# Embedding lookups, a feature-interaction contraction and a three-layer MLP for 2048 rows

A Trainium2 kernel in raw Bass, and a series of changes to it. Each change is traced through the code, then its result is given.

Seven small tables are cut into 64 chunks of 125 rows. For each half of the batch, the vector engine compares `ids_h` with row numbers into the ring `onehot`, the tensor engine multiplies each slot by the bf16 `parts` into one of two `look_ps` banks, and `take_rows` sums the parts into `e_all`; the other tables arrive by indirect DMA. The first half is looked up before the main loop, and the second half is spread over the first steps of the loop over eight groups, in which values are spread, transposed, multiplied with x0 in `prod`, contracted with `coef` and passed through three layers. Engines are ordered by semaphores alone: `onehot_ready` and `onehot_used` guard the ring, `looked_up` guards the banks, and matmuls complete in program order. Preparation buffers such as `table_sb` are views of `prod`, which the main loop later overwrites.

## The inputs

The reference program's inputs, by name, type and shape:

~~~text
dense_ctx: float32 [2048, 16]
ids: int32 [2048, 16]
tbl_0: float32 [12500, 16]
tbl_1: float32 [1250, 16]
tbl_2: float32 [1000, 16]
tbl_3: float32 [1250, 16]
tbl_4: float32 [12500, 16]
tbl_5: float32 [125000, 16]
tbl_6: float32 [125000, 16]
tbl_7: float32 [125000, 16]
tbl_8: float32 [1250, 16]
tbl_9: float32 [1000, 16]
tbl_10: float32 [12500, 16]
tbl_11: float32 [1000, 16]
tbl_12: float32 [1250, 16]
tbl_13: float32 [12500, 16]
tbl_14: float32 [1250, 16]
tbl_15: float32 [1250, 16]
r_x0: float32 [2048, 39, 16]
W_top1: float32 [272, 512]
b_top1: float32 [512]
W_top2: float32 [512, 256]
b_top2: float32 [256]
W_top3: float32 [256, 1]
L0_rec_w: float32 [16, 16, 16]
L0_rec_alpha: float32 [624, 16]
L0_rec_hv: float32 [16, 16, 1]
~~~

## The kernel

This version passes the check below.

~~~python
from contextlib import ExitStack
import numpy as np
import concourse.bass as bass
from concourse import mybir
F32 = mybir.dt.float32
F32R = mybir.dt.float32r
F16 = mybir.dt.float16
BF16 = mybir.dt.bfloat16
I32 = mybir.dt.int32
ALU = mybir.AluOpType
ACT = mybir.ActivationFunctionType
AX_X = mybir.AxisListType.X
P = 128
VOCAB = [12500, 1250, 1000, 1250, 12500, 125000, 125000, 125000, 1250, 1000, 12500, 1000, 1250, 12500, 1250, 1250]
B, F, H, D, K = 2048, 39, 16, 16, 16
S = len(VOCAB)
E = S * D
REP = F
BLOCK = S * D
J = 8
ONE_HOT = [2, 9, 11, 1, 3, 8, 12]
GATHERED = [s for s in range(S) if s not in ONE_HOT]
RC = 125
CHUNKS = [VOCAB[s] // RC for s in ONE_HOT]
CHUNK0 = [sum(CHUNKS[:n]) for n in range(len(ONE_HOT))]
NCHUNK = sum(CHUNKS)
PARTS = 3
TILES = B // P
HALF = B // 2
HT = HALF // P
GB = 256
TPG = GB // P
SLOTS = 7
GROUPS = B // GB
HP = H // 2
F8 = -(-F // 8)
FM = 32
MC = J // 2
NC = MC + 1
EXW = MC * P + P
XLP = (NC + 1) // 2
N1, N2 = 512, 256
DC = 16
def first_value(f):
    return BLOCK * f // REP
def spread_runs():
    runs = []
    for lo, hi in ((0, FM), (FM, F)):
        for odd in (0, 1):
            fs = list(range(lo + odd, hi, 2))
            while fs:
                n = 1
                while n < len(fs) and first_value(fs[n]) == first_value(fs[0]) + 13 * n:
                    n += 1
                n -= n > 1 and first_value(fs[n - 1]) + J > E
                width = min(J, E - first_value(fs[0]))
                runs.append((fs[0], n, first_value(fs[0]), width))
                fs = fs[n:]
    return runs
RUNS = spread_runs()
NSMALL = len(ONE_HOT)
LOOKUPS = [(n, c) for n in range(NSMALL) for c in range(CHUNKS[n])]
LATE_STEPS = 12
def late_lookups(step):
    if not 0 <= step < LATE_STEPS:
        return range(0)
    return range(NCHUNK * step // LATE_STEPS, NCHUNK * (step + 1) // LATE_STEPS)
def shape_constants():
    e = np.arange(F * BLOCK).reshape(F, D, D)
    first = np.array([first_value(f) for f in range(F)])[:, None, None, None]
    slot = (e[:, :, None, :] // REP) == first + np.arange(J)[None, None, :, None]
    slot_mask = np.zeros((F8 * 8, D, P), np.float32)
    slot_mask[0:F] = slot.reshape(F, D, P)
    slot_mask = slot_mask.reshape(F8, P, P).transpose(1, 0, 2).reshape(P, F8 * P)
    slot_block = (np.arange(P)[:, None] // D == np.arange(J)[None]).astype(np.float32)
    rows = np.arange(P)
    half = np.stack([rows // FM % 2 == 0, rows // FM % 2 == 1, rows // 64 == 0, rows // 64 == 1], 1)
    table_row = np.concatenate([np.arange(P)[:, None] * c + np.arange(c) for c in CHUNKS], 1)
    return slot_mask, np.concatenate([slot_block, half, table_row], 1).astype(np.float32)
def dlrm_tower(nc, ids, ids_t, small_tables, tables, x0_g, dense_t, alpha, w_hv, w1z, w1d, w2, b2, w3,
               slot_mask, masks, y):
    with ExitStack() as ctx:
        def sb(name, shape, dt=F32):
            return ctx.enter_context(nc.sbuf_tensor(name, shape, dt))
        def sem(name):
            return ctx.enter_context(nc.semaphore(name))
        ident = sb("ident", [P, P])
        ids_sb = sb("ids_sb", [P, TILES, S], I32)
        e_all = sb("e_all", [P, TILES * E])
        spread = sb("spread", [P, 2, TPG, EXW])
        xl = sb("xl", [P, 2, NC, GB])
        x0_main = sb("x0_main", [P, 2, HP, GB])
        x0_last = sb("x0_last", [P, 2, HP, GB])
        prod = sb("prod", [P, NC, HP, GB])
        coef = sb("coef", [P, NC, HP, 2 * K])
        z_sb = sb("z_sb", [P, 2, 2, GB])
        h1_sb = sb("h1_sb", [P, N1 // P, GB])
        h2_sb = sb("h2_sb", [P, N2 // P, GB])
        y_sb = sb("y_sb", [P, GROUPS, GB // 4])
        dense_sb = sb("dense_sb", [P, B], F32R)
        w1z_sb = sb("w1z_sb", [P, 2, N1])
        w1d_sb = sb("w1d_sb", [P, N1], F32R)
        w2_sb = sb("w2_sb", [P, N1 // P, N2])
        b2_sb = sb("b2_sb", [P, N2 // P])
        w3_sb = sb("w3_sb", [P, N2 // P])
        masks_sb = sb("masks_sb", [P, J + 4 + NCHUNK])
        block_sb, half_sb, row_sb = masks_sb[:, 0:J], masks_sb[:, J:J + 4], masks_sb[0:RC, J + 4:J + 4 + NCHUNK]
        parts = sb("parts", [RC, NCHUNK, PARTS, D], BF16)
        ids_h = sb("ids_h", [RC, NSMALL, B], F16)
        onehot = sb("onehot", [RC, SLOTS, HALF], BF16)
        alpha_sb = sb("alpha_sb", [P, F8, K])
        w_hv_sb = sb("w_hv_sb", [P, K * H + K])
        wh_sb = sb("wh_sb", [P, K, H])
        bsum_sb = sb("bsum_sb", [P, F + 1, K])
        arena = prod[:, :, :, :].rearrange("p c h b -> p (c h b)")
        at = [0]
        def early(n):
            at[0] += n
            assert at[0] <= NC * HP * GB
            return arena[:, at[0] - n:at[0]]
        mask_sb = early(F8 * P)
        alpha_block = early(F8 * 8 * K).rearrange("p (c f k) -> p c f k", c=F8, f=8)
        wblock = early(K * J * H).rearrange("p (k j h) -> p k j h", k=K, j=J)
        blast = early(K * 2 * 8 * J).rearrange("p (k h f j) -> p k h f j", k=K, h=2, j=J)
        table_sb = early(NCHUNK * D)[0:RC, :].rearrange("p (c d) -> p c d", d=D)
        rest_sb = early(NCHUNK * D)[0:RC, :].rearrange("p (c d) -> p c d", d=D)
        ids_i = early(2 * HALF)[0:RC, :].bitcast(I32).rearrange("p (a b) -> p a b", a=2)
        dense_f = [spread[:, a, :, :].rearrange("p t c -> p (t c)")[:, 0:HALF] for a in range(2)]
        w1d_f = z_sb[:, 0, :, :].rearrange("p a b -> p (a b)")
        bank = [ctx.enter_context(nc.psum_tensor(f"bank{i}", [P, 512], F32)) for i in range(8)]
        z_ps = bank[0:2]
        t_ps = bank[2:4]
        h1_ps = bank[4:6]
        h2_ps = h1_ps[1]
        y_ps = h1_ps[0]
        look_ps = bank[6:8]
        b_ps, c_ps, c4_ps = bank[0:2], bank[2], bank[3]
        prep_in = sem("prep_in")
        masks_in = sem("masks_in")
        coef_in = sem("coef_in")
        table_in = sem("table_in")
        mlp_in = sem("mlp_in")
        pads_done = sem("pads_done")
        dense_in = sem("dense_in")
        dense_zeroed = sem("dense_zeroed")
        dense_high = sem("dense_high")
        dense_low = sem("dense_low")
        ident_done = sem("ident_done")
        ids_in = sem("ids_in")
        staged = [sem(f"staged{i}") for i in range(2)]
        ids_ready = sem("ids_ready")
        wh_done = sem("wh_done")
        alpha_spread = sem("alpha_spread")
        bsum_done = sem("bsum_done")
        bsum_copied = sem("bsum_copied")
        lhs_done = sem("lhs_done")
        c_done = sem("c_done")
        coef_done = sem("coef_done")
        split_step = sem("split_step")
        onehot_ready = sem("onehot_ready")
        onehot_used = sem("onehot_used")
        looked_up = sem("looked_up")
        gathered = [sem(f"gathered{i}") for i in range(2)]
        x0_in = [sem(f"x0_in{i}") for i in range(2)]
        spread_ready = sem("spread_ready")
        transposed = sem("transposed")
        xl_ready = sem("xl_ready")
        product_ready = sem("product_ready")
        contracted = sem("contracted")
        z_ready = sem("z_ready")
        h1_summed = sem("h1_summed")
        h1_ready = sem("h1_ready")
        h2_summed = sem("h2_summed")
        h2_ready = sem("h2_ready")
        y_summed = sem("y_summed")
        y_ready = sem("y_ready")
        stored = sem("stored")
        PREP_LOADS, MLP_LOADS, X0_LOADS, DENSE_LOADS = 2, 4, 4, 12
        block = ctx.enter_context(nc.Block())
        @block.sync
        def _(sp):
            sp.dma_start(masks_sb[:, :], masks).then_inc(masks_in, 16)
            sp.dma_start(alpha_sb[:, :, :], alpha.rearrange("(c p) k -> p c k", p=P)).then_inc(prep_in, 16)
            sp.dma_start(mask_sb, slot_mask).then_inc(prep_in, 16)
            sp.dma_start(w_hv_sb[:, :], w_hv.unsqueeze(0).broadcast_to([J, D, K * H + K])).then_inc(coef_in, 16)
            sp.dma_start(table_sb, small_tables.rearrange("p (c d) -> p c d", d=D)).then_inc(table_in, 16)
            sp.wait_ge(dense_zeroed, 3)
            for q in range(4):
                rows = slice(32 * q, 32 * q + DC + 1)
                for a in range(2):
                    sp.dma_start(dense_f[a][rows, :], dense_t[:, a * HALF:(a + 1) * HALF]).then_inc(dense_in, 16)
                sp.dma_start(w1d_f[rows, :], w1d).then_inc(dense_in, 16)
            def load_x0(g, p):
                if g >= 2:
                    sp.wait_ge(product_ready, NC * (g - 1))
                mine = x0_g[g:g + 1]
                for j in range(2):
                    sp.dma_start(x0_main[64 * j:64 * j + 2 * FM, p, :, :],
                                 mine[0, :, 0:FM, :]).then_inc(x0_in[p], 16)
                for odd in range(2):
                    sp.dma_start(x0_last[64 * odd:64 * odd + 64, p, :, :],
                                 mine[0, odd, FM:FM + 8, :].unsqueeze(1).broadcast_to(
                                     [8, J, HP * GB])).then_inc(x0_in[p], 16)
            load_x0(0, 0)
            load_x0(1, 1)
            sp.dma_start(w1z_sb[:, :, :], w1z.rearrange("(a p) n -> p a n", p=P)).then_inc(mlp_in, 16)
            sp.dma_start(w2_sb[:, :, :], w2.rearrange("(a p) n -> p a n", p=P)).then_inc(mlp_in, 16)
            sp.dma_start(w3_sb[:, :], w3.rearrange("(a p) n -> p (a n)", p=P),
                         allow_slow_non_contiguous=True).then_inc(mlp_in, 16)
            for g in range(2, GROUPS):
                load_x0(g, g % 2)
            sp.wait_ge(y_ready, GROUPS)
            sp.dma_start(y.rearrange("(g q b) a -> q g (b a)", g=GROUPS, q=4), y_sb[0:97:32, :, :]).then_inc(stored, 16)
            sp.wait_ge(stored, 16)
        @block.gpsimd
        def _(pool):
            pool.dma_start(ids_sb[:, :, :], ids.rearrange("(t p) s -> p t s", p=P)).then_inc(ids_in, 16)
            pool.memset(ident[:, :], 0.0).then_inc(ident_done, 1)
            pool.wait_ge(ident_done, 1)
            pool.affine_select(out=ident[:, :], in_=ident[:, :], compare_op=ALU.not_equal, fill=1.0, base=0,
                               pattern=[[-1, P]], channel_multiplier=1).then_inc(ident_done, 1)
            pool.wait_ge(ids_in, 16)
            per_group = 16 * TPG * len(GATHERED)
            for g in range(GROUPS):
                if g >= 2:
                    pool.wait_ge(gathered[g % 2], per_group * (g // 2))
                for t in range(g * TPG, (g + 1) * TPG):
                    for s in GATHERED:
                        pool.indirect_dma_start(
                            out=e_all[:, t * E + s * D:t * E + (s + 1) * D], out_offset=None,
                            in_=tables[s], in_offset=bass.IndirectOffsetOnAxis(ap=ids_sb[:, t, s:s + 1], axis=0),
                        ).then_inc(gathered[g % 2], 16)
        @block.scalar
        def _(act):
            def stage_ids(i):
                n, a = i % NSMALL, i // NSMALL
                act.dma_start(ids_i[:, i % 2, :], ids_t[n:n + 1, a * HALF:(a + 1) * HALF].broadcast_to(
                    [RC, HALF])).then_inc(staged[i % 2], 16)
            def cast_ids(i):
                n, a = i % NSMALL, i // NSMALL
                act.wait_ge(staged[i % 2], 16 * (i // 2 + 1))
                act.activation(ids_h[:, n, a * HALF:(a + 1) * HALF], ids_i[:, i % 2, :], ACT.Copy).then_inc(ids_ready, 1)
                if i + 2 < 2 * NSMALL:
                    act.wait_ge(ids_ready, i + 1)
                    stage_ids(i + 2)
            stage_ids(0)
            stage_ids(1)
            act.dma_start(b2_sb[:, :], b2.rearrange("(a p) -> p a", p=P), allow_slow_non_contiguous=True).then_inc(mlp_in, 16)
            for i in range(NSMALL):
                cast_ids(i)
            act.wait_ge(dense_in, 16 * DENSE_LOADS)
            for a in range(2):
                act.activation(dense_sb[:, a * HALF:(a + 1) * HALF], dense_f[a], ACT.Copy).then_inc(dense_high, 1)
            act.activation(w1d_sb[:, :], w1d_f, ACT.Copy).then_inc(dense_high, 1)
            for i in range(NSMALL, 2 * NSMALL):
                cast_ids(i)
            def spread_group(g, p):
                act.wait_ge(gathered[p], 16 * TPG * len(GATHERED) * (g // 2 + 1))
                act.wait_ge(looked_up, NSMALL * (g // (GROUPS // 2) + 1))
                last = None
                for f0, count, i0, width in RUNS:
                    for odd in range(2):
                        src = window(g, i0, count, width)
                        if f0 < FM:
                            dst = spread[:, p, :, 0:MC * P].rearrange("p t (j h f) -> p t j h f", j=J, h=2)[
                                :, :, 0:width, odd, f0:f0 + 2 * count - 1:2]
                        else:
                            dst = spread[:, p, :, MC * P:EXW].rearrange("p t (h f j) -> p t h f j", h=2, f=8)[
                                :, :, odd, f0 - FM:f0 - FM + 2 * count - 1:2, 0:width].rearrange("p t f j -> p t j f")
                        last = act.activation(dst, src, ACT.Copy)
                last.then_inc(spread_ready, 1)
            def window(g, i0, count, width):
                first = e_all[:, g * TPG * E + i0:g * TPG * E + i0 + 1]
                return bass.AP(first.tensor, first.offset, [list(first.ap[0]), [E, TPG], [1, width], [13, count]])
            def copy_xl(g, p):
                for i in range(XLP):
                    act.wait_ge(transposed, XLP * g + (i + 1))
                    n = min(2, NC - 2 * i)
                    act.activation(xl[:, p, 2 * i:2 * i + n, :],
                                   t_ps[(p + i) % 2][:, 0:n * GB].rearrange("p (a b) -> p a b", a=n),
                                   ACT.Copy).then_inc(xl_ready, 1)
            def relu1(m):
                for i in range(2):
                    act.wait_ge(h1_summed, 2 * m + (i + 1))
                    act.activation(h1_sb[:, 2 * i:2 * i + 2, :],
                                   h1_ps[i][:, :].rearrange("p (a b) -> p a b", a=2), ACT.Relu).then_inc(h1_ready, 1)
            def relu2(m):
                act.wait_ge(h2_summed, m + 1)
                for a in range(2):
                    act.activation(h2_sb[:, a, :], h2_ps[:, a * GB:(a + 1) * GB], ACT.Relu,
                                   bias=b2_sb[:, a:a + 1]).then_inc(h2_ready, 1)
            def copy_y(m):
                act.wait_ge(y_summed, m + 1)
                act.activation(y_sb[:, m, :], y_ps[:, 0:GB // 4], ACT.Copy).then_inc(y_ready, 1)
            def copy_z(g, p):
                act.wait_ge(contracted, NC * (g + 1))
                act.activation(z_sb[:, p, :, :], z_ps[p][:, :].rearrange("p (a b) -> p a b", a=2),
                               ACT.Copy).then_inc(z_ready, 1)
            act.wait_ge(pads_done, 1)
            act.wait_ge(mlp_in, 16 * MLP_LOADS)
            spread_group(0, 0)
            copy_xl(0, 0)
            spread_group(1, 1)
            for g in range(GROUPS):
                p = g % 2
                if g < GROUPS - 1:
                    copy_xl(g + 1, 1 - p)
                if g > 0:
                    relu1(g - 1)
                if g < GROUPS - 2:
                    spread_group(g + 2, p)
                if g > 0:
                    relu2(g - 1)
                    copy_y(g - 1)
                copy_z(g, p)
            relu1(GROUPS - 1)
            relu2(GROUPS - 1)
            copy_y(GROUPS - 1)
        @block.vector
        def _(dve):
            for a in range(2):
                dve.memset(dense_f[a], 0.0).then_inc(dense_zeroed, 1)
            dve.memset(w1d_f, 0.0).then_inc(dense_zeroed, 1)
            def split_dense():
                dve.wait_ge(dense_high, 3)
                for a in range(2):
                    cols = slice(a * HALF, (a + 1) * HALF)
                    dve.tensor_tensor(dense_sb[64:P, cols], dense_f[a][64:P, :], dense_sb[64:P, cols],
                                      ALU.subtract).then_inc(dense_low, 1)
                for q in (32, 96):
                    dve.tensor_tensor(w1d_sb[q:q + 32, :], w1d_f[q:q + 32, :], w1d_sb[q:q + 32, :],
                                      ALU.subtract).then_inc(dense_low, 1)
                dve.wait_ge(dense_low, 4)
                pads = spread[:, :, :, MC * P:EXW].rearrange("p a t (h c) -> p (a t) h c", h=2)
                dve.memset(pads[:, :, :, (F - FM) * J - 1:64], 0.0).then_inc(pads_done, 1)
            def split_tables():
                dve.wait_ge(table_in, 16)
                dve.tensor_copy(parts[:, :, 0, :], table_sb).then_inc(split_step, 1)
                dve.wait_ge(split_step, 1)
                dve.tensor_tensor(rest_sb, table_sb, parts[:, :, 0, :], ALU.subtract).then_inc(split_step, 1)
                dve.wait_ge(split_step, 2)
                dve.tensor_copy(parts[:, :, 1, :], rest_sb).then_inc(split_step, 1)
                dve.wait_ge(split_step, 3)
                dve.tensor_tensor(parts[:, :, 2, :], rest_sb, parts[:, :, 1, :], ALU.subtract).then_inc(split_step, 1)
            def spread_alpha():
                dve.wait_ge(prep_in, 16 * PREP_LOADS)
                dve.tensor_tensor(alpha_block, alpha_sb[:, :, :].unsqueeze(2).broadcast_to([P, F8, 8, K]),
                                  block_sb.unsqueeze(1).unsqueeze(3).broadcast_to([P, F8, 8, K]),
                                  ALU.mult).then_inc(alpha_spread, 1)
            def coef_operands():
                dve.wait_ge(coef_in, 16)
                dve.tensor_tensor(wh_sb[:, :, :], w_hv_sb[:, 0:K * H].rearrange("p (k h) -> p k h", k=K),
                                  w_hv_sb[:, K * H:].unsqueeze(2).broadcast_to([P, K, H]), ALU.mult).then_inc(wh_done, 1)
                dve.wait_ge(wh_done, 1)
                dve.tensor_tensor(wblock, wh_sb[:, :, :].unsqueeze(2).broadcast_to([P, K, J, H]),
                                  block_sb.unsqueeze(1).unsqueeze(3).broadcast_to([P, K, J, H]),
                                  ALU.mult).then_inc(lhs_done, 1)
                dve.wait_ge(bsum_done, 1)
                dve.tensor_copy(bsum_sb[:, 0:FM, :],
                                b_ps[0][:, :].rearrange("p (f k) -> p f k", k=K)).then_inc(bsum_copied, 1)
                dve.tensor_copy(bsum_sb[:, FM:FM + 8, :],
                                b_ps[1][:, 0:8 * K].rearrange("p (f k) -> p f k", k=K)).then_inc(bsum_copied, 1)
                dve.wait_ge(bsum_copied, 2)
                for h in range(2):
                    dve.tensor_tensor(
                        blast[:, :, h, :, :], bsum_sb[:, FM:FM + 8, :].rearrange("p f k -> p k f").unsqueeze(3).broadcast_to([P, K, 8, J]),
                        block_sb.unsqueeze(1).unsqueeze(2).broadcast_to([P, K, 8, J]), ALU.mult).then_inc(lhs_done, 1)
            def copy_coef():
                dve.wait_ge(c_done, 1)
                for h in range(2):
                    dve.tensor_scalar(
                        coef[:, 0:MC, :, h * K:(h + 1) * K].rearrange("p c a k -> p (c a) k"),
                        c_ps[:, :].rearrange("p (k c) -> p c k", k=K), half_sb[:, h:h + 1], None,
                        ALU.mult).then_inc(coef_done, 1)
                    dve.tensor_scalar(
                        coef[:, MC, :, h * K:(h + 1) * K],
                        c4_ps[:, 0:K * H].rearrange("p (k a h) -> p h a k", k=K, h=2)[:, h], half_sb[:, 2 + h:3 + h], None,
                        ALU.mult).then_inc(coef_done, 1)
            def make_onehot(a, i):
                n, c = LOOKUPS[i]
                at = a * NCHUNK + i
                if at >= SLOTS:
                    dve.wait_ge(onehot_used, at - SLOTS + 1)
                if c == 0:
                    dve.wait_ge(ids_ready, a * NSMALL + n + 1)
                dve.tensor_scalar(onehot[:, at % SLOTS, :], ids_h[:, n, a * HALF:(a + 1) * HALF],
                                  row_sb[:, i:i + 1], None, ALU.is_equal).then_inc(onehot_ready, 1)
            def take_rows(a, n):
                dve.wait_ge(onehot_used, a * NCHUNK + CHUNK0[n] + CHUNKS[n])
                s = ONE_HOT[n]
                dve.tensor_reduce(
                    e_all[:, :].rearrange("p (t i) -> p t i", i=E)[:, a * HT:(a + 1) * HT, s * D:(s + 1) * D],
                    look_ps[(a * NSMALL + n) % 2][:, 0:HT * PARTS * D].rearrange("p (t c d) -> p t d c", t=HT, c=PARTS),
                    AX_X, ALU.add).then_inc(looked_up, 1)
            def lookup_step(a, i):
                make_onehot(a, i)
                n, c = LOOKUPS[i]
                if n > 0 and c == 5:
                    take_rows(a, n - 1)
            dve.wait_ge(masks_in, 16)
            spread_alpha()
            coef_operands()
            split_tables()
            for i, (n, c) in enumerate(LOOKUPS):
                lookup_step(0, i)
                if (n, c) == (1, CHUNKS[1] - 1):
                    copy_coef()
                if (n, c) == (3, CHUNKS[3] - 1):
                    split_dense()
            take_rows(0, NSMALL - 1)
            for g in range(GROUPS):
                p = g % 2
                dve.wait_ge(x0_in[p], 16 * X0_LOADS * (g // 2 + 1))
                for c in range(NC):
                    dve.wait_ge(xl_ready, XLP * g + (c // 2 + 1))
                    if g > 0:
                        dve.wait_ge(contracted, NC * (g - 1) + (c + 1))
                    x0 = x0_main if c < MC else x0_last
                    dve.tensor_tensor(prod[:, c, :, :], x0[:, p, :, :],
                                      xl[:, p, c, :].unsqueeze(1).broadcast_to([P, HP, GB]),
                                      ALU.mult).then_inc(product_ready, 1)
                    for i in late_lookups(NC * g + c - 1):
                        lookup_step(1, i)
                    if NC * g + c == LATE_STEPS:
                        take_rows(1, NSMALL - 1)
        @block.tensor
        def _(pe):
            def sum_alpha():
                pe.wait_ge(prep_in, 16 * PREP_LOADS)
                pe.wait_ge(alpha_spread, 1)
                for c in range(F8):
                    last = pe.matmul(b_ps[c // 4][:, c % 4 * P:(c % 4 + 1) * P], mask_sb[:, c * P:(c + 1) * P],
                                     alpha_block[:, c, :, :].rearrange("p f k -> p (f k)"), start=True, stop=True)
                last.then_inc(bsum_done, 1)
            def make_coef(k):
                if k == 0:
                    pe.wait_ge(bsum_copied, 2)
                    pe.wait_ge(lhs_done, 3)
                for j in range(2):
                    for odd in range(2):
                        row = 64 * j + 32 * odd
                        pe.matmul(c_ps[row:row + FM, k * MC * HP:(k + 1) * MC * HP], bsum_sb[:, 0:FM, k],
                                  wblock[:, k, j::2, odd::2], start=True, stop=True)
                last = pe.matmul(c4_ps[:, k * H:(k + 1) * H], blast[:, k, :, :, :].rearrange("p h f j -> p (h f j)"),
                                 wh_sb[:, k, :], start=True, stop=True)
                if k == K - 1:
                    last.then_inc(c_done, 1)
            def look_up(a, i):
                n, c = LOOKUPS[i]
                at = a * NCHUNK + i
                turn = a * NSMALL + n
                if c == 0 and turn >= 2:
                    pe.wait_ge(looked_up, turn - 1)
                pe.wait_ge(onehot_ready, at + 1)
                for t in range(HT):
                    last = pe.matmul(look_ps[turn % 2][:, t * PARTS * D:(t + 1) * PARTS * D],
                                     onehot[:, at % SLOTS, t * P:(t + 1) * P],
                                     parts[:, i, :, :].rearrange("p c d -> p (c d)"),
                                     start=(c == 0 and t == 0), stop=(c == CHUNKS[n] - 1), skip_group_check=True)
                last.then_inc(onehot_used, 1)
            sum_alpha()
            for k in range(K):
                make_coef(k)
            pe.wait_ge(split_step, 4)
            for i in range(NCHUNK):
                look_up(0, i)
            def transpose_values(g, p):
                pe.wait_ge(spread_ready, g + 1)
                for i in range(XLP):
                    if g > 0 or i >= 2:
                        pe.wait_ge(xl_ready, XLP * g + (i - 1))
                    for c in range(2 * i, min(2 * i + 2, NC)):
                        for t in range(TPG):
                            col = c % 2 * GB + t * P
                            last = pe.transpose(t_ps[(p + i) % 2][:, col:col + P],
                                                spread[:, p, t, c * P:(c + 1) * P], ident[:, :])
                    last.then_inc(transposed, 1)
            def contract(g, p, c):
                pe.wait_ge(product_ready, NC * g + (c + 1))
                for a in range(2):
                    for q in range(4):
                        last = pe.matmul(z_ps[p][32 * q:32 * q + 32, a * GB:(a + 1) * GB], coef[:, c, 4 * a + q, :],
                                         prod[:, c, 4 * a + q, :], start=(c == 0 and a == 0), stop=(c == NC - 1),
                                         skip_group_check=True)
                last.then_inc(contracted, 1)
            def layer1(m, p, i):
                if m > 0 and i == 0:
                    pe.wait_ge(y_ready, m)
                for a in range(2):
                    out = h1_ps[i][:, a * GB:(a + 1) * GB]
                    cols = slice((2 * i + a) * P, (2 * i + a + 1) * P)
                    pe.matmul(out, w1d_sb[:, cols], dense_sb[:, m * GB:(m + 1) * GB], start=True, stop=False)
                    pe.matmul(out, w1z_sb[:, 0, cols], z_sb[:, p, 0, :], start=False, stop=False)
                    last = pe.matmul(out, w1z_sb[:, 1, cols], z_sb[:, p, 1, :], start=False, stop=True)
                last.then_inc(h1_summed, 1)
            def layer2(m):
                pe.wait_ge(h1_ready, 2 * m + 2)
                for a in range(2):
                    for c in range(N1 // P):
                        last = pe.matmul(h2_ps[:, a * GB:(a + 1) * GB], w2_sb[:, c, a * P:(a + 1) * P],
                                         h1_sb[:, c, :], start=(c == 0), stop=(c == N1 // P - 1))
                last.then_inc(h2_summed, 1)
            def layer3(m):
                pe.wait_ge(h2_ready, 2 * m + 2)
                for a in range(2):
                    for q in range(4):
                        last = pe.matmul(y_ps[32 * q:32 * q + 1, 0:GB // 4], w3_sb[:, a:a + 1],
                                         h2_sb[:, a, q * (GB // 4):(q + 1) * (GB // 4)], start=(a == 0), stop=(a == 1))
                last.then_inc(y_summed, 1)
            pe.wait_ge(ident_done, 2)
            pe.wait_ge(coef_done, 4)
            pe.wait_ge(mlp_in, 16 * (MLP_LOADS))
            pe.wait_ge(dense_low, 4)
            transpose_values(0, 0)
            for g in range(GROUPS):
                p = g % 2
                if g < GROUPS - 1:
                    transpose_values(g + 1, 1 - p)
                for c in range(NC):
                    contract(g, p, c)
                    if g > 0 and c == 0:
                        pe.wait_ge(z_ready, g)
                    if g > 0 and c < 2:
                        layer1(g - 1, 1 - p, c)
                    if g > 0 and c == 3:
                        layer2(g - 1)
                    for i in late_lookups(NC * g + c):
                        look_up(1, i)
                if g > 0:
                    layer3(g - 1)
            pe.wait_ge(z_ready, GROUPS)
            m, p = GROUPS - 1, (GROUPS - 1) % 2
            layer1(m, p, 0)
            layer1(m, p, 1)
            layer2(m)
            layer3(m)
def kernel(dense_ctx, ids, r_x0, W_top1, b_top1, W_top2, b_top2, W_top3, L0_rec_w, L0_rec_alpha, L0_rec_hv, **tables):
    import numpy as _np
    import concourse.bacc as _bacc
    from concourse import mybir as _mybir
    from concourse.bass_utils import run_bass_kernel_spmd as _run
    flat = lambda a: _np.ascontiguousarray(_np.asarray(a))
    ids, w1, hv = flat(ids), flat(W_top1), flat(L0_rec_hv)
    slot_mask, masks = shape_constants()
    x0 = _np.zeros((B, FM + 8, H), _np.float32)
    x0[:, 0:F] = flat(r_x0)
    arrays = {
        "ids": ids,
        "ids_t": flat(ids[:, ONE_HOT].T),
        **{f"tbl_{s}": flat(tables[f"tbl_{s}"]) for s in GATHERED},
        "x0_g": flat(x0.reshape(GROUPS, GB, FM + 8, HP, 2).transpose(0, 4, 2, 3, 1).reshape(GROUPS, 2, FM + 8, HP * GB)),
        "small_tables": _np.concatenate([flat(tables[f"tbl_{s}"]).reshape(RC, -1) for s in ONE_HOT], 1),
        "dense_t": _np.concatenate([flat(dense_ctx).T, _np.ones((1, B), _np.float32)], 0),
        "alpha": _np.concatenate([flat(L0_rec_alpha), _np.zeros(((8 * F8 - F) * S, K), _np.float32)], 0),
        "w_hv": _np.concatenate([flat(L0_rec_w).transpose(2, 0, 1).reshape(D, K * H), hv[:, :, 0].T], 1),
        "w1z": flat(w1[:K * H].reshape(K, H, N1).transpose(1, 0, 2).reshape(K * H, N1)),
        "w1d": _np.concatenate([w1[K * H:], flat(b_top1)[None]], 0),
        "w2": flat(W_top2),
        "b2": flat(b_top2),
        "w3": flat(W_top3),
        "slot_mask": slot_mask,
        "masks": masks,
    }
    nc = _bacc.Bacc("TRN2", target_bir_lowering=False, num_devices=1)
    aps = {n: nc.dram_tensor(n, a.shape, _mybir.dt.from_np(a.dtype), kind="ExternalInput").ap() for n, a in arrays.items()}
    table_aps = {s: aps.pop(f"tbl_{s}") for s in GATHERED}
    y = nc.dram_tensor("y", (B, 1), _mybir.dt.float32, kind="ExternalOutput").ap()
    dlrm_tower(nc, tables=table_aps, y=y, **aps)
    return _run(nc, [arrays], core_ids=[0]).results[0]["y"]
~~~

## The check

Each version is built for the chip and then run in the instruction-level simulator with its race detector on. The run must end, and the outputs must be finite and agree with the reference within bounds. A version can fail by a data race (a PSUM bank conflict among them), a semaphore race, a deadlock, NaN or inf, wrong values, a read of memory that it has not written, or a refusal by the build. The simulator fills memory that was never written with NaN and refuses most reads of bytes that still belong to an earlier tile.

## Change 1, to the kernel above

~~~diff
--- before.py
+++ after.py
@@ -395,7 +395,7 @@
             def lookup_step(a, i):
                 make_onehot(a, i)
                 n, c = LOOKUPS[i]
-                if n > 0 and c == 5:
+                if n > 0 and c == 6:
                     take_rows(a, n - 1)
             dve.wait_ge(masks_in, 16)
             spread_alpha()
@@ -419,8 +419,9 @@
                     dve.tensor_tensor(prod[:, c, :, :], x0[:, p, :, :],
                                       xl[:, p, c, :].unsqueeze(1).broadcast_to([P, HP, GB]),
                                       ALU.mult).then_inc(product_ready, 1)
-                    for i in late_lookups(NC * g + c - 1):
-                        lookup_step(1, i)
+                    if NC * g + c > 0:
+                        for i in late_lookups(NC * g + c - 1):
+                            lookup_step(1, i)
                     if NC * g + c == LATE_STEPS:
                         take_rows(1, NSMALL - 1)
         @block.tensor
~~~

The change moves `take_rows(a, n - 1)` in `lookup_step` from chunk 5 to chunk 6 and guards the vector engine's late lookups with `NC * g + c > 0`. Two things are to be checked: whether every `looked_up` wait in `look_up` is met by a `take_rows` that does not itself depend on that lookup, and whether the guarded loop still visits the same lookups as the tensor engine's.

`CHUNKS` is [8, 8, 8, 10, 10, 10, 10], so every table has a chunk 6. In `look_up`, turn 7a + n stops at chunk 0 until `looked_up` reaches turn - 1, which covers `take_rows` up to the table two turns back. That call is issued at chunk 6 of the table one turn back, or, for turn 8, before the main loop.

At chunk 6 of table n, `make_onehot` awaits `onehot_used` >= 64a + CHUNK0[n] + 6 - 7 + 1, and `take_rows(a, n - 1)` awaits 64a + CHUNK0[n]: the same number. It counts only lookups of earlier tables. The last stop among those is for turn 7a + n - 1, which needs calls already issued. Turns 7 and 8 need 6 and 7 increments, and the first half makes 7. No wait depends on itself.

`NC * g + c` is 0 once, and the argument there is -1. The line `if not 0 <= step < LATE_STEPS:` already returns `range(0)` for it, so the guard skips an empty loop. Steps 0 to 11 still run on both engines and cover lookups 0 to 63.

Verdict: it passes the check.

Result: the version passed the check.

## Change 2, to the kernel above

~~~diff
--- before.py
+++ after.py
@@ -30,7 +30,7 @@
 HT = HALF // P
 GB = 256
 TPG = GB // P
-SLOTS = 7
+SLOTS = 8
 GROUPS = B // GB
 HP = H // 2
 F8 = -(-F // 8)
~~~

The change raises `SLOTS` from 7 to 8, so `onehot` holds one more slot and its slot index and reuse wait follow. Two things are to be checked: whether the larger `onehot` fits in SBUF beside the other buffers, and whether the `onehot_used` wait in `make_onehot` still covers the last read of the slot being overwritten.

Summed over the `sb` calls, a partition holds 202,432 bytes at seven slots; `prod` takes 40,960 of them, `ids_h` 28,672 and `onehot` 14,336. One slot is `HALF` = 1,024 bf16 values, or 2,048 bytes, so eight slots bring the sum to 204,480. The Trainium skill's page "SBUF — State Buffer" gives about 208 KiB usable per partition, 212,992 bytes. The buffer fits.

`make_onehot` writes slot `at % SLOTS`, and with eight slots its last reader is `look_up` number at - 8. That lookup runs eight matmuls, and the increment rides on the last of them, so `onehot_used` reaches at - 7 when all eight have read the slot. The wait is for `at - SLOTS + 1`, which is at - 7. The first eight one-hots meet fresh slots and skip the wait.

The wait is also reachable: chunk 5 of table n asks for CHUNK0[n] - 2, plus 64 in the second half. Those lookups belong to earlier tables, whose stops on `looked_up` need calls already issued, so the `take_rows` call that follows is reached.

Verdict: it passes the check.

Result: the version passed the check.

## Change 3, to the kernel above

~~~diff
--- before.py
+++ after.py
@@ -395,7 +395,7 @@
             def lookup_step(a, i):
                 make_onehot(a, i)
                 n, c = LOOKUPS[i]
-                if n > 0 and c == 5:
+                if n > 0 and c == 3:
                     take_rows(a, n - 1)
             dve.wait_ge(masks_in, 16)
             spread_alpha()
~~~

The change makes `lookup_step` call `take_rows(a, n - 1)` at chunk 3 of the next table instead of chunk 5. Two things are to be checked: whether the `onehot_used` count that `take_rows` awaits is reachable from one-hots already issued, and whether its read of `look_ps` finishes before `look_up` writes that bank for a later table.

At chunk 3 of table n the vector engine has issued one-hots up to 64a + CHUNK0[n] + 3. `take_rows(a, n - 1)` awaits `onehot_used` >= 64a + CHUNK0[n], which is the lookups of tables before n, and all their one-hots are issued. `make_onehot` for chunk 3 awaited only CHUNK0[n] - 3 in the same numbering. On the tensor engine the last stop before that count is chunk 0 of table n - 1, which needs 7a + n - 2 increments of `looked_up`. Calls for tables up to n - 3 of this half, and all 7 of the first half when a is 1, supply them, and they precede this call. The count is reachable.

`take_rows` reads bank `(a * NSMALL + n) % 2` of its own turn. The next turn writes the other bank. The turn after that writes the same bank, and at chunk 0 `look_up` awaits `looked_up` >= turn - 1. That number includes the increment of the `tensor_reduce` two turns back, raised when it completes. The read therefore ends before the bank is written again.

Verdict: it passes the check.

Result: the version passed the check.

## Change 4, on top of change 2

~~~diff
--- before.py
+++ after.py
@@ -179,6 +179,7 @@
         block = ctx.enter_context(nc.Block())
         @block.sync
         def _(sp):
+            sp.dma_start(table_sb, small_tables.rearrange("p (c d) -> p c d", d=D)).then_inc(table_in, 16)
             sp.dma_start(masks_sb[:, :], masks).then_inc(masks_in, 16)
             sp.dma_start(alpha_sb[:, :, :], alpha.rearrange("(c p) k -> p c k", p=P)).then_inc(prep_in, 16)
             sp.dma_start(mask_sb, slot_mask).then_inc(prep_in, 16)
@@ -395,7 +396,7 @@
             def lookup_step(a, i):
                 make_onehot(a, i)
                 n, c = LOOKUPS[i]
-                if n > 0 and c == 5:
+                if n > 0 and c == 6:
                     take_rows(a, n - 1)
             dve.wait_ge(masks_in, 16)
             spread_alpha()
~~~

The change adds a load of `small_tables` into `table_sb` at the head of the sync queue, keeps the existing one, and moves `take_rows` from chunk 5 to chunk 6. Two things are to be checked: whether `look_up` and `take_rows` still satisfy each other's waits, and whether the `table_in` wait in `split_tables` orders its reads after every write to `table_sb`.

With eight slots, chunk 6 of table n awaits `onehot_used` >= CHUNK0[n] - 1 in `make_onehot` and CHUNK0[n] in `take_rows`. These count lookups of earlier tables, whose stops on `looked_up` need only calls already issued. The two functions satisfy each other.

`table_sb` is a view of `arena`, hence of `prod`, and both loads write all its 125 rows. The sync queue issues the first load, four others, then the second load, with no `wait_ge` among them. The Trainium skill's page "DMA: Bandwidth & Descriptors" says two DMAs on one queue are not ordered in their writes, and tells the author to make the issuing engine wait on the first one's semaphore before it issues the second. The two writes race.

The wait `dve.wait_ge(table_in, 16)` is a second fault. A 125-row copy uses 5 engines, so by that page the sequencer posts 11 at once; two loads can give 22 before any data lands. The write pair comes first, since `split_tables` stands behind `bsum_done`. The pair writes equal bytes, but the early count lets `split_tables` read rows that have not landed.

Verdict: it fails with a data race.

Result: the version failed with a data race.

~~~text
RaceCondition: Single-core race (core 0)
WRITE(prod) without proper synchronization with prior op WRITE(prod) that updates table_in to 16, but this WRITE only waited on table_in >= 0. Both are SDMA packets (numbered per (queue, engine) ring, over the whole run, in the order their producers registered them): prior is packets on HWDGE queue of SP (qSPDynamicHW) engines 0,1,2,3,4 (#0 on engine 0); current is packets on HWDGE queue of SP (qSPDynamicHW) engines 0,1,2,3,4 (#5 on engine 0): same ring (engine 0), but no packet from #0 up to (not including) #5 carries DMB or WB, and a bit on the later packet itself orders nothing before it. R [cut]
[cut]
~~~

## Change 5, to the kernel above

~~~diff
--- before.py
+++ after.py
@@ -395,7 +395,7 @@
             def lookup_step(a, i):
                 make_onehot(a, i)
                 n, c = LOOKUPS[i]
-                if n > 0 and c == 5:
+                if n > 0 and c == SLOTS:
                     take_rows(a, n - 1)
             dve.wait_ge(masks_in, 16)
             spread_alpha()
~~~

The change makes `lookup_step` call `take_rows(a, n - 1)` when the chunk number equals `SLOTS`, which is 7, instead of 5. Two things are to be checked: whether every table in `CHUNKS` has a chunk of that number, and whether the `onehot_used` wait in `make_onehot` before that call can be met without the `looked_up` increment the call supplies.

`CHUNKS` is [8, 8, 8, 10, 10, 10, 10], so chunk numbers run to at least 7 in every table. With `SLOTS` at 7, `c == SLOTS` is true once in each; in the tables of eight chunks it is the last chunk. Tables 1 to 6 therefore each make one call, and the table 6 calls stand outside `lookup_step`, giving seven per half.

At chunk 7 of table n, `make_onehot` awaits `onehot_used` >= 64a + CHUNK0[n] + 7 - 7 + 1. That is one more than the earlier tables supply, so chunk 0 of table n must itself have been looked up. That lookup stops for `looked_up` >= 7a + n - 1, which is the calls for tables up to n - 2.

The call about to be made is for table n - 1 and would be increment 7a + n, one beyond what the lookup needs. For n = 1 in the second half, the lookup needs 7 increments, and the first half has made 7. The wait is met without the call's own increment.

Verdict: it passes the check.

Result: the version passed the check.

## Change 6, on top of change 3

~~~diff
--- before.py
+++ after.py
@@ -30,7 +30,7 @@
 HT = HALF // P
 GB = 256
 TPG = GB // P
-SLOTS = 7
+SLOTS = 9
 GROUPS = B // GB
 HP = H // 2
 F8 = -(-F // 8)
~~~

The change raises `SLOTS` from 7 to 9 in the version that calls `take_rows` at chunk 3. Two things are to be checked: whether the enlarged `onehot` and all other buffers stay within a partition's usable SBUF, and whether `make_onehot` and `look_up` agree on the slot and the `onehot_used` count when `at` passes from the first half to the second.

A slot is 1,024 bf16 values, 2,048 bytes, so `onehot` grows from 14,336 bytes to 18,432. The `sb` calls together come to 202,432 bytes per partition with seven slots, so to 206,528 with nine. The Trainium skill's page "SBUF — State Buffer" puts the usable part of a partition at about 208 KiB, 212,992 bytes. About 6 KiB remain, and everything fits.

Both functions compute `at = a * NCHUNK + i` and address `at % SLOTS`. One-hot 63 uses slot 0, and the second half starts with 64 in slot 1. The earlier user of slot 1 is lookup 55, which raises `onehot_used` to 56; `make_onehot` awaits 64 - 9 + 1 = 56. Before it, `take_rows(0, NSMALL - 1)` has already awaited 64, so the whole first half has been read.

On the other side, `look_up` awaits `onehot_ready` >= 65 for one-hot 64, and the vector engine's 65th increment is that one. At chunk 3 of table n the ring wait is CHUNK0[n] - 5, lookups of earlier tables, so each `take_rows` call is reached.

Verdict: it passes the check.

Result: the version passed the check.

## Change 7, on top of change 5

~~~diff
--- before.py
+++ after.py
@@ -60,11 +60,19 @@
 RUNS = spread_runs()
 NSMALL = len(ONE_HOT)
 LOOKUPS = [(n, c) for n in range(NSMALL) for c in range(CHUNKS[n])]
-LATE_STEPS = 12
+SPLIT_FIRST = CHUNK0[3]
+TAKE_AT = 5
+SUM_AT, OPERANDS_AT, BLAST_AT, COEF_AT = 7, 10, 14, 17
+DENSE_AT = 45
+LATE_FIRST = 14
+LATE_STEPS = 11
 def late_lookups(step):
-    if not 0 <= step < LATE_STEPS:
+    if step < 0:
+        return range(LATE_FIRST)
+    if step >= LATE_STEPS:
         return range(0)
-    return range(NCHUNK * step // LATE_STEPS, NCHUNK * (step + 1) // LATE_STEPS)
+    return range(LATE_FIRST + (NCHUNK - LATE_FIRST) * step // LATE_STEPS,
+                 LATE_FIRST + (NCHUNK - LATE_FIRST) * (step + 1) // LATE_STEPS)
 def shape_constants():
     e = np.arange(F * BLOCK).reshape(F, D, D)
     first = np.array([first_value(f) for f in range(F)])[:, None, None, None]
@@ -395,7 +403,7 @@
             def lookup_step(a, i):
                 make_onehot(a, i)
                 n, c = LOOKUPS[i]
-                if n > 0 and c == SLOTS:
+                if n > 0 and c == 6:
                     take_rows(a, n - 1)
             dve.wait_ge(masks_in, 16)
             spread_alpha()
~~~

The change gives `late_lookups` a first batch of 14 for negative steps, spreads the rest over 11 steps, adds constants, and calls `take_rows` at chunk 6. Two things are to be checked: whether the tensor engine runs `look_up` for every second-half one-hot the vector engine makes, and whether `take_rows(1, NSMALL - 1)` at `LATE_STEPS` comes after the last late lookup.

The vector engine calls `late_lookups(NC * g + c - 1)`, so its arguments start at -1, and `if step < 0:` returns `range(14)`: one-hots 64 to 77. The tensor engine's second-half loop calls `late_lookups(NC * g + c)`, which starts at step 0 with range 14 to 17. Its first second-half lookup is `look_up(1, 14)`; lookups 0 to 13 are made on one side only.

`LATE_STEPS` is 11. At product 11 the vector engine runs `late_lookups(10)`, the range 59 to 63, and `take_rows(1, NSMALL - 1)` follows it. That order holds.

The first half ends with `onehot_used` at 64. After product 0 the vector engine makes one-hots 64 to 70, whose waits are 58 to 64. One-hot 71 awaits 65, and `onehot_ready` stands at 71. The tensor engine, after its first `contract`, enters `look_up(1, 14)`: `at` is 78, chunk 6 of table 1, and it awaits `onehot_ready` >= 79. Increment 65 lies behind that wait, and increment 72 lies behind the vector engine's. Neither moves.

Verdict: it deadlocks.

Result: the version deadlocked.

~~~text
DeadlockException: Deadlock detected!
simulate(): machine quiescent with 44 timeline(s) still parked — deadlock:
  core 0 I-1103: parked on SemWait { wait: SyncWait { sync_type: semaphore, id: 124, ant_name: Some("onehot_used"), wait_mode: sem_ge_imm, wait_value: Some(65), wait_reg: None }, receive_overhead_ns: 7 }
  core 0 I-1105: parked on DeviceAcquire { device: Engine { engine: DVE, component: WAIT_STAGE }, role: OTHER, parts: DeviceParts { mask: 65535, mode: 0 } }
  core 0 I-2069: parked on DeviceAcquire { device: Engine { engine: PE, component: WAIT_STAGE }, role: OTHER, parts: DeviceParts { mask: 65535, mode: 0 } }
  core 0 I-2069: parked on SemWait { wait: SyncWait { sync_type: semaphore, id: 123, ant_name: Some("onehot_ready"), wait_mode: sem_ge_imm, wait_value: Some(79), wait_reg: None }, receive_overhead_ns: 29 }
[cut]
~~~

## Change 8, on top of change 2

~~~diff
--- before.py
+++ after.py
@@ -32,6 +32,7 @@
 TPG = GB // P
 SLOTS = 8
 GROUPS = B // GB
+STAGES = 3
 HP = H // 2
 F8 = -(-F // 8)
 FM = 32
@@ -60,11 +61,19 @@
 RUNS = spread_runs()
 NSMALL = len(ONE_HOT)
 LOOKUPS = [(n, c) for n in range(NSMALL) for c in range(CHUNKS[n])]
-LATE_STEPS = 12
+SPLIT_FIRST = CHUNK0[3]
+TAKE_AT = 5
+SUM_AT, OPERANDS_AT, BLAST_AT, COEF_AT = 7, 10, 14, 17
+DENSE_AT = 45
+LATE_FIRST = 14
+LATE_STEPS = 11
 def late_lookups(step):
-    if not 0 <= step < LATE_STEPS:
+    if step < 0:
+        return range(LATE_FIRST)
+    if step >= LATE_STEPS:
         return range(0)
-    return range(NCHUNK * step // LATE_STEPS, NCHUNK * (step + 1) // LATE_STEPS)
+    return range(LATE_FIRST + (NCHUNK - LATE_FIRST) * step // LATE_STEPS,
+                 LATE_FIRST + (NCHUNK - LATE_FIRST) * (step + 1) // LATE_STEPS)
 def shape_constants():
     e = np.arange(F * BLOCK).reshape(F, D, D)
     first = np.array([first_value(f) for f in range(F)])[:, None, None, None]
@@ -395,7 +404,7 @@
             def lookup_step(a, i):
                 make_onehot(a, i)
                 n, c = LOOKUPS[i]
-                if n > 0 and c == 5:
+                if n > 0 and c == 6:
                     take_rows(a, n - 1)
             dve.wait_ge(masks_in, 16)
             spread_alpha()
@@ -458,12 +467,17 @@
                                      parts[:, i, :, :].rearrange("p c d -> p (c d)"),
                                      start=(c == 0 and t == 0), stop=(c == CHUNKS[n] - 1), skip_group_check=True)
                 last.then_inc(onehot_used, 1)
-            sum_alpha()
-            for k in range(K):
-                make_coef(k)
             pe.wait_ge(split_step, 4)
+            made = 0
             for i in range(NCHUNK):
+                if i == SPLIT_FIRST:
+                    pe.wait_ge(split_step, 8)
                 look_up(0, i)
+                if i == SUM_AT:
+                    sum_alpha()
+                while made < K and i >= COEF_AT + made * (NCHUNK - 1 - COEF_AT) // (K - 1):
+                    make_coef(made)
+                    made += 1
             def transpose_values(g, p):
                 pe.wait_ge(spread_ready, g + 1)
                 for i in range(XLP):
@@ -507,6 +521,8 @@
                         last = pe.matmul(y_ps[32 * q:32 * q + 1, 0:GB // 4], w3_sb[:, a:a + 1],
                                          h2_sb[:, a, q * (GB // 4):(q + 1) * (GB // 4)], start=(a == 0), stop=(a == 1))
                 last.then_inc(y_summed, 1)
+            for i in late_lookups(-1):
+                look_up(1, i)
             pe.wait_ge(ident_done, 2)
             pe.wait_ge(coef_done, 4)
             pe.wait_ge(mlp_in, 16 * (MLP_LOADS))
~~~

The change reworks `late_lookups`, adds constants, moves `take_rows` to chunk 6, interleaves `sum_alpha` and `make_coef` with first-half lookups, and runs 14 second-half lookups early. Two things are to be checked: whether the vector engine's increments of `split_step` reach 8, and whether the tensor engine's first `split_step` wait can be met before `sum_alpha` raises the `bsum_done` that `coef_operands` awaits.

`split_tables` holds four `.then_inc(split_step, 1)` and is called once, so the semaphore ends at 4. `pe.wait_ge(split_step, 8)` stands at lookup `SPLIT_FIRST` = CHUNK0[3] = 24 and can never be met. It lies behind 24 lookups, so an earlier stop decides.

The tensor block now begins with `pe.wait_ge(split_step, 4)`. `sum_alpha()` runs after lookup `SUM_AT` = 7, behind that wait. The vector engine runs `spread_alpha()`, `coef_operands()` and `split_tables()` in that order, and `coef_operands` contains `dve.wait_ge(bsum_done, 1)`, which the last matmul of `sum_alpha` raises.

The vector engine writes `alpha_block`, `wh_sb` and `wblock` and stops with `bsum_done` at 0, so `split_step` is still 0. The tensor engine waits for 4 of it and cannot reach `sum_alpha`. The circle is closed before the first lookup. A further fault lies later: `look_up(1, i)` for the early batch precedes `transpose_values(0, 0)`, while the vector engine makes those one-hots after product 0, which needs the transposed values.

Verdict: it deadlocks.

Result: the version deadlocked.

~~~text
DeadlockException: Deadlock detected!
simulate(): machine quiescent with 17 timeline(s) still parked — deadlock:
  core 0 I-1358: parked on SemWait { wait: SyncWait { sync_type: semaphore, id: 122, ant_name: Some("split_step"), wait_mode: sem_ge_imm, wait_value: Some(4), wait_reg: None }, receive_overhead_ns: 12 }
  core 0 I-3355: parked on SemWait { wait: SyncWait { sync_type: semaphore, id: 96, ant_name: Some("barrier_Pool_Activation_PE_DVE_SP_gather"), wait_mode: sem_ge_imm, wait_value: Some(4), wait_reg: None }, receive_overhead_ns: 8 }
  core 0 I-624: parked on SemWait { wait: SyncWait { sync_type: semaphore, id: 105, ant_name: Some("pads_done"), wait_mode: sem_ge_imm, wait_value: Some(1), wait_reg: None }, receive_overhead_ns: 4 }
[cut]
~~~

## Change 9, on top of change 2

~~~diff
--- before.py
+++ after.py
@@ -60,11 +60,19 @@
 RUNS = spread_runs()
 NSMALL = len(ONE_HOT)
 LOOKUPS = [(n, c) for n in range(NSMALL) for c in range(CHUNKS[n])]
-LATE_STEPS = 12
+SPLIT_FIRST = CHUNK0[3]
+TAKE_AT = 5
+SUM_AT, OPERANDS_AT, BLAST_AT, COEF_AT = 7, 10, 14, 17
+DENSE_AT = 45
+LATE_FIRST = 14
+LATE_STEPS = 11
 def late_lookups(step):
-    if not 0 <= step < LATE_STEPS:
+    if step < 0:
+        return range(LATE_FIRST)
+    if step >= LATE_STEPS:
         return range(0)
-    return range(NCHUNK * step // LATE_STEPS, NCHUNK * (step + 1) // LATE_STEPS)
+    return range(LATE_FIRST + (NCHUNK - LATE_FIRST) * step // LATE_STEPS,
+                 LATE_FIRST + (NCHUNK - LATE_FIRST) * (step + 1) // LATE_STEPS)
 def shape_constants():
     e = np.arange(F * BLOCK).reshape(F, D, D)
     first = np.array([first_value(f) for f in range(F)])[:, None, None, None]
~~~

The change makes `late_lookups` return the first 14 lookups for a negative step and divide the others over 11 steps, and adds several constants. Two things are to be checked: whether `take_rows(1, NSMALL - 1)` still follows the vector engine's last `lookup_step`, and whether both engines' calls of `late_lookups` cover the same second-half lookups, so that `onehot_ready` and `onehot_used` counts match.

`LATE_STEPS` is 11, and step 10 yields 14 + 50 * 10 // 11 = 59 up to 63. The vector engine runs that step at product 11 and then meets `NC * g + c == LATE_STEPS`, so `take_rows(1, NSMALL - 1)` follows the last `lookup_step`. This place holds.

The vector engine's arguments `NC * g + c - 1` start at -1, for which `return range(LATE_FIRST)` gives lookups 0 to 13. The tensor engine's arguments `NC * g + c` start at 0, whose range is 14 to 17. So fourteen one-hots, numbers 64 to 77, have no `look_up`, and the two sides' counts no longer match.

After the first half `onehot_used` is 64. Following product 0 the vector engine makes one-hots 64 to 71, with waits 57 to 64. One-hot 72 awaits 72 - 8 + 1 = 65, with `onehot_ready` at 72. The tensor engine finishes its first `contract` and begins `look_up(1, 14)`, number 78 and chunk 6 of table 1, which awaits `onehot_ready` >= 79. Each engine's next increment lies behind its own wait, so both stay there.

Verdict: it deadlocks.

Result: the version deadlocked.

~~~text
DeadlockException: Deadlock detected!
simulate(): machine quiescent with 43 timeline(s) still parked — deadlock:
  core 0 I-1104: parked on SemWait { wait: SyncWait { sync_type: semaphore, id: 124, ant_name: Some("onehot_used"), wait_mode: sem_ge_imm, wait_value: Some(65), wait_reg: None }, receive_overhead_ns: 11 }
  core 0 I-2068: parked on DeviceAcquire { device: Engine { engine: PE, component: WAIT_STAGE }, role: OTHER, parts: DeviceParts { mask: 65535, mode: 0 } }
  core 0 I-2068: parked on SemWait { wait: SyncWait { sync_type: semaphore, id: 123, ant_name: Some("onehot_ready"), wait_mode: sem_ge_imm, wait_value: Some(79), wait_reg: None }, receive_overhead_ns: 29 }
  core 0 I-2069: parked on DeviceAcquire { device: Engine { engine: PE, component: WAIT_STAGE }, role: OTHER, parts: DeviceParts { mask: 65535, mode: 0 } }
[cut]
~~~
